# A change to a kernel

A Trainium2 kernel in raw Bass. Each change is traced through the code before it is run; then its result is given, and at the end why.

## The inputs

From the reference program:

~~~python
kernel_name = 'mk_gnn_preln_d1_gnn_r8_8f3944'
_drawn_inputs = setup_inputs
def setup_inputs(seed: int=0):
    np.random.seed(seed)
    _w = jnp.asarray
    def _rec_inputs():
        import jax
        import jax.numpy as jnp
        _gk = jax.random.key(seed)
        x = -0.0003929 + 0.9999 * jax.random.normal(jax.random.fold_in(_gk, 1), (1250, 512), jnp.float32)
        src = jax.random.randint(jax.random.fold_in(_gk, 2), (40000,), 0, 1250, jnp.int32)
        dst = jnp.minimum((1250 * jax.random.uniform(jax.random.fold_in(_gk, 3), (40000,)) ** 2.0).astype(jnp.int32), 9999)
        _o = jnp.argsort(dst, stable=True)
        src = src[_o]
        dst = dst[_o]
        return (x, src, dst)
    x, src, dst = _rec_inputs()
    def _L0_gnn_setup():
        import jax, jax.numpy as jnp
        import numpy as np
        N_NODES = 4096
        N_EDGES = 32768
        D = 512
        NUM_EXPERTS = 4
        TOP_K = 2
        LAYERS = 2
        key = jax.random.key(seed)
        ks = jax.random.split(key, 8)
        x = jax.random.normal(ks[0], (N_NODES, D), dtype=jnp.float32)
        edge_index = jax.random.randint(ks[1], (2, N_EDGES), 0, N_NODES, dtype=jnp.int64)
        s = 1.0 / np.sqrt(D)
        gate_W = jax.random.uniform(ks[2], (D, NUM_EXPERTS), jnp.float32, -s, s)
        gate_b = jax.random.uniform(ks[3], (NUM_EXPERTS,), jnp.float32, -s, s)
        Wl = jax.random.uniform(ks[4], (NUM_EXPERTS, LAYERS, D, D), jnp.float32, -s, s)
        bl = jax.random.uniform(ks[5], (NUM_EXPERTS, LAYERS, D), jnp.float32, -s, s)
        Wr = jax.random.uniform(ks[6], (NUM_EXPERTS, LAYERS, D, D), jnp.float32, -s, s)
        return {'x': x, 'gate_W': gate_W, 'gate_b': gate_b, 'Wl': Wl, 'bl': bl, 'Wr': Wr, 'edge_index': edge_index}
    _L0_gnn_all = _L0_gnn_setup()
    _L0_gnn_in = {k: v for k, v in _L0_gnn_all.items() if k in ('gate_W', 'gate_b', 'Wl', 'bl', 'Wr')}
    del _L0_gnn_all
    return {'x': x, 'src': src, 'dst': dst, 'L0_gnn_gate_W': _L0_gnn_in['gate_W'], 'L0_gnn_gate_b': _L0_gnn_in['gate_b'], 'L0_gnn_Wl': _L0_gnn_in['Wl'], 'L0_gnn_bl': _L0_gnn_in['bl'], 'L0_gnn_Wr': _L0_gnn_in['Wr']}
def setup_inputs(seed=0):
    import zlib
    import numpy as np
    out = dict(_drawn_inputs(seed))
    spreads = {}
    factors = {'L0_gnn_gate_b': 4.584, 'L0_gnn_bl': 6.056}
    for name, (base, spread) in spreads.items():
        noise = np.random.default_rng([zlib.crc32(name.encode()), seed]).standard_normal(out[name].shape)
        drawn = base * np.exp(spread * noise) if base else spread * noise
        out[name] = jnp.asarray(drawn.astype(out[name].dtype))
    for name, factor in factors.items():
        out[name] = (out[name] * factor).astype(out[name].dtype)
    return out
~~~

## The kernel

This version passes the check below. Parts that the changes do not touch are left out, as marked.

~~~python
from contextlib import ExitStack
import concourse.bass as bass
from concourse import mybir
ALU = mybir.AluOpType
ACT = mybir.ActivationFunctionType
AX = mybir.AxisListType
F32 = mybir.dt.float32
F16 = mybir.dt.float16
F8 = mybir.dt.float8e4
I32 = mybir.dt.int32
U8 = mybir.dt.uint8
P = 128
WIN = 48
CREDIT = 1
ACT_B = 4
SLOTS = 4
HSCALE = 1024.0
YSCALE = 2.0 ** -24
EXP1 = 1 << 23
TINY = 2.0 ** -60
def sage_moe_kernel(nc, x, src, dst, gate_W, gate_b, Wl, bl, Wr, out):
    N, D = x.shape
    E, L = Wl.shape[0], Wl.shape[1]
    NE = src.shape[0]
    FC = D // P
    NT = (N + P - 1) // P
    ROWS = [min(P, N - t * P) for t in range(NT)]
    TAIL = ROWS[-1]
    CH = 5
    EP = 125
    EG = CH * EP
    G = NE // EG
    assert G * EG == NE and G == 64 and G % SLOTS == 0
    AW = NT * WIN
    assert AW <= 512
    NWIN = (N + WIN - 1) // WIN
    CW = 1300
    assert CW >= N - 1 + WIN and CW >= NWIN * WIN
    NC = [(0, 417), (417, 417), (834, 416)]
    NCW = 417
    L0 = FC * len(NC)
    RING = L0 + NT
    assert RING - SLOTS >= L0 and L0 % 2 == 0 and NT % 2 == 0
    with ExitStack() as ctx:
# ... lines 45 to 50 left out
        ring = [psum(f"ring{i}", [P, 512]) for i in range(SLOTS)]
        ps_z = [psum(f"ps_z{i}", [P, 512]) for i in range(2)]
        ps_a = [psum(f"ps_a{i}", [P, 512]) for i in range(2)]
        C = sb("C", [P, NT * CW], F16)
        C_rest = sb("C_rest", [P, NT * CW], F8)
# ... lines 56 to 59 left out
        W16b = sb("W16b", [P, 2, 2, FC, D], F16)
        Wb16 = sb("Wb16", [P, 2, 2, FC, P], F16)
        wrA = sb("wrA", [P, E * FC], F32)
        ones32 = sb("ones32", [P, 1], F32)
        wbmax = sb("wbmax", [P, 2], F32)
        bsc = sb("bsc", [P, 2, 4], F32)
        hbound = sb("hbound", [P, E], F32)
        nslo_c = sb("nslo_c", [EP, CH, G], F32)
        W32 = sb("W32", [P, 2, FC * D], F32)
# ... lines 69 to 71 left out
        inv_bc = sb("inv_bc", [P, N], F32)
        bias1 = sb("bias1", [P, D], F32)
        zt = sb("zt", [P, 3, D], F32)
        ident = sb("ident", [P, P], F32)
# ... lines 76 to 78 left out
        minmax = sb("minmax", [G, 2], F32)
# ... lines 80 to 90 left out
        gW = sb("gW", [P, FC, E], F32)
        gb = sb("gb", [P, E], F32)
        logit = sb("logit", [P, NT, E], F32)
# ... lines 94 to 99 left out
        inv_col = sb("inv_col", [P, NT], F32)
        inv_s = sb("inv_s", [P, NT], F32)
        b_rows = sb("b_rows", [E * FC, P], F32)
        b0T = sb("b0T", [P, E * FC], F32)
        bmax = sb("bmax", [P, E], F32)
        bmaxA = sb("bmaxA", [P, E], F32)
# ... lines 106 to 108 left out
        sc = sb("sc", [P, 16], F32)
# ... lines 110 to 112 left out
        hotB = W16b.ap().rearrange("p a b c d -> p (a b c d)")[0:EP, 0:SLOTS * CH * P].rearrange(
            "p (u c b) -> p u c b", u=SLOTS, c=CH)
        Wst = W32.ap()[:, 1, 0:2 * FC * P].rearrange("p (s w) -> p s w", s=2)
        w32_flat = W32.ap().rearrange("p a b -> p (a b)")
        def edge_tmp(k):
# ... lines 118 to 140 stand in the diff
        r_in = [sem(f"r_in{k}") for k in range(len(NC))]
        NB = E * FC
        x_in = [sem(f"x_in{j}") for j in range(NT // 2)]
        x_rows = x.rearrange("(o n) d -> o n d", o=1)
# ... lines 145 to 151 left out
        def _(sp):
            sp.dma_start(dst_i.bitcast(I32), dst.rearrange("(g e) -> g e", e=EG)).then_inc(S["dst_in"], 16)
            sp.dma_start(src_i.bitcast(I32), src.rearrange("(g e) -> g e", e=EG)).then_inc(S["src_in"], 16)
            for j in range(NT // 2):
# ... lines 156 to 159 left out
                else:
                    sp.dma_start(acc[:, t, :], x[t * P:(t + 1) * P, :]).then_inc(x_in[j], 16)
                    sp.dma_start(acc[0:TAIL, t + 1, :], x[(t + 1) * P:N, :]).then_inc(x_in[j], 16)
            sp.dma_start(gW[:], gate_W.rearrange("(c p) e -> p c e", p=P)).then_inc(S["consts_in"], 16)
            sp.dma_start(gb[:], gate_b.partition_broadcast(P)).then_inc(S["consts_in"], 16)
            for e in range(E):
                sp.dma_start(b_rows[e * FC:(e + 1) * FC, :], bl[e, 0, :].rearrange("(c p) -> c p", p=P)
                             ).then_inc(S["consts_in"], 16)
            def load_block(b):
                e, c = b // FC, b % FC
                if b >= 2:
                    sp.wait_ge(S["wb_lo"], b - 1)
# ... lines 172 to 185 left out
            with sp.Fori(0, E) as e:
                for i in range(L0):
                    c, k, w = i // len(NC), i % len(NC), NC[i % len(NC)][1]
                    if i == 0:
                        sp.wait_ge(S["tile_done"], CREDIT + e * NT)
                        sp.dma_start(bias1[:], bl[bass.ds(e, 1), 1, :].rearrange("a d -> (a d)"
                                                                                 ).partition_broadcast(P)
                                     ).then_inc(S["b1_in"], 16)
                    if i >= len(NC):
                        sp.wait_ge(S["l0_sum"], e * L0 + i - len(NC) + 1)
                    sp.dma_start(zt[:, k, 0:w], R_dram[bass.ds(e, 1), c, k, :, 0:w].rearrange("o p n -> (o p) n")
                                 ).then_inc(r_in[k], 16)
            for t in range(NT):
                sp.wait_ge(S["tile_done"], CREDIT + (E - 1) * NT + t + 1)
                sp.dma_start(out[t * P:t * P + ROWS[t], :], acc[0:ROWS[t], t, :]).then_inc(S["out_done"], 16)
            sp.wait_ge(S["out_done"], 16 * NT)
        @block.gpsimd
        def _(pool):
            nc.gpsimd.memset(ident[:], 0.0).then_inc(S["ident_ready"], 1)
# ... lines 205 to 209 left out
            def wait_and_load(q):
                if q == 0:
                    pool.wait_ge(S["edges_T"], 1)
                else:
                    pool.wait_ge(S["Whi_ready"], q)
                    pool.wait_ge(S["Wlo_ready"], q)
                if q == 1:
                    pool.wait_ge(S["wb_lo"], NB)
                pool.dma_start(W32v[:, 0], Wl_q[q]).then_inc(S["w_in"], 16)
                if q % 2 == 1:
                    pool.dma_start(W32v[:, 1], Wr_q[q]).then_inc(S["w_in"], 16)
            def all_max(q):
                pool.wait_ge(S["wmax_ready"], q + 1)
# ... lines 223 to 241 stand in the diff
                r = ROWS[t]
                act.wait_ge(S["xn_ready"], t + 1)
                nc.scalar.activation(y[0:r, 0, t, :], zt[0:r, t % 3, :], ACT.Relu).then_inc(S["h16hi_ready"], 1)
            def high_parts_T(t):
                r = ROWS[t]
                act.wait_ge(S["hT_ps"], t + 1)
# ... lines 248 to 258 stand in the diff
                    nc.scalar.activation(W16a[:, 0, :, :].rearrange("p c d -> p (c d)"), W32[:, 0, :],
                                         ACT.Copy, scale=sc[:, 0:1]).then_inc(S["Whi_ready"], 1)
# ... lines 261 to 270 stand in the diff
                act.wait_ge(r_stored[k], 16 * (b + 1))
                nc.scalar.activation(tmp32[:, k, 0:w], ps_r[k][:, 0:w], ACT.Copy, scale=bsc[:, s, 1:2]
                                     ).then_inc(S["r_evac"], 1)
            def source_rows(u, g):
                act.wait_ge(S["counted"], g + 1)
                for c in range(ACT_B):
                    nc.scalar.activation(absB[:, u % 2, c, :], iota16[0:EP, 0:P], ACT.Abs,
                                         bias=nslo_c[:, c, bass.ds(g, 1)]).then_inc(S["absB_ready"], 1)
                act.wait_ge(S["absB_ready"], ACT_B * (g + 1))
                nc.scalar.activation(hotB[:, u, 0:ACT_B, :], absB[:, u % 2, :, :], ACT.Relu, scale=-1.0,
                                     bias=ones32[0:EP, :]).then_inc(S["hotB_ready"], 1)
            def block(b, s, rows, last):
                for u in range(SLOTS):
# ... lines 284 to 287 left out
                    if u == 2 and not last:
                        block_hi(b + 1, 1 - s)
            def blocks(rows):
                with act.Fori(0, NB // 2 - 1) as i:
                    block(i * 2, 0, rows, False)
# ... lines 293 to 299 stand in the diff
            with act.If(need_slow == 0):
                source_rows(0, 0)
                source_rows(1, 1)
                blocks(True)
            with act.Else():
                blocks(False)
            for i in range(L0):
# ... lines 307 to 313 stand in the diff
                nc.scalar.activation(aT[:, 0, c, n0:n0 + w], tmp32[:, k, 0:w], ACT.Copy
                                     ).then_inc(S["agg0_hi"], 1)
            def expert(e, last):
                for i in range(L0):
                    c, k, (n0, w) = i // len(NC), i % len(NC), NC[i % len(NC)]
                    if i == 0:
                        act.wait_ge(S["t_ready"], CREDIT + e * NT)
                        split_hi(e * 2 + 1, 1)
                    act.wait_ge(S["l0_sum"], e * L0 + i + 1)
                    nc.scalar.activation(h1T[:, 0, c, n0:n0 + w], tmp32[:, k, 0:w], ACT.Relu,
                                         bias=bs[:, c:c + 1], scale=sc[:, 6:7]).then_inc(S["l0_hi"], 1)
                    act.wait_ge(S["l0_hi"], e * L0 + i + 1)
                    nc.scalar.activation(tmp32[:, k, 0:w], tmp32[:, k, 0:w], ACT.Relu,
                                         bias=bs[:, c:c + 1], scale=sc[:, 6:7]).then_inc(S["l0_out"], 1)
                for t in range(NT):
                    i, r = L0 + t, ROWS[t]
                    act.wait_ge(S["ring_full"], L0 + e * RING + i + 1)
                    nc.scalar.activation(y[0:r, 0, t, :], ring[i % SLOTS][0:r, :], ACT.Copy, scale=YSCALE
                                         ).then_inc(S["y_hi"], 1)
                for t in range(NT):
                    r = ROWS[t]
                    act.wait_ge(S["t_ready"], CREDIT + e * NT + t + 1)
                    nc.scalar.activation(zt[0:r, t % 3, :], zt[0:r, t % 3, :], ACT.Relu,
                                         scale=gate_now[0:r, t:t + 1]).then_inc(S["relu_ready"], 1)
# ... lines 338 to 342 left out
        def slow_columns(dve, V, w):
            def then(ins, k):
                ins.then_inc(S["slow_evac"], 1)
                dve.wait_ge(S["slow_evac"], w * 6 + k)
# ... lines 347 to 358 left out
        def _(dve):
            chain = [0]
            def link(ins):
                chain[0] += 1
                ins.then_inc(S["dve"], 1)
                dve.wait_ge(S["dve"], chain[0])
            V = nc.vector
            for k, n in enumerate(("y_lo", "t_ready", "tile_done", "z_read", "slow_read")):
# ... lines 367 to 369 left out
            V.memset(done_mark[:, 9:10], 0.0).then_inc(S["r_evac"], len(NC))
            for k in range(len(NC)):
                V.memset(done_mark[:, 10 + k:11 + k], 0.0).then_inc(r_stored[k], 16)
            V.memset(ones32[:], 1.0)
            V.memset(ones16[:], 1.0)
            V.memset(mv[:], 1.0)
            V.memset(logit[:], 0.0)
# ... lines 377 to 394 stand in the diff
            V.tensor_copy(row[0:EP, 1, :], ring[3][0:EP, G:2 * G])
            V.tensor_copy(dst_c, pc[0])
            V.tensor_copy(shi_c, pc[1])
            V.tensor_scalar(nslo_c[:], pc[2], -1.0, None, ALU.mult).then_inc(S["nslo_ready"], 1)
            link(V.tensor_copy(slo_c, pc[2]))
# ... lines 400 to 406 left out
            link(V.tensor_tensor(chk[:, 2, 0:G - 3], mx[:, 0:G - 3], mn[:, 3:G], ALU.subtract))
            V.tensor_reduce(chk3[:, 0:1], chk[:, 0, :], AX.X, ALU.max)
            V.tensor_reduce(chk3[:, 1:2], chk[:, 1, 0:G - 1], AX.X, ALU.max)
            link(V.tensor_reduce(chk3[:, 2:3], chk[:, 2, 0:G - 3], AX.X, ALU.max))
            V.tensor_scalar(chk3[:, 3:4], chk3[:, 0:1], float(WIN), None, ALU.is_ge)
            V.tensor_scalar(chk3[:, 4:5], chk3[:, 1:2], 0.0, None, ALU.is_gt)
# ... lines 413 to 424 stand in the diff
            link(ins)
            V.tensor_scalar(rs[:, 0, :], mv[:, :, 1], 1e-5, None, ALU.add).then_inc(S["bn_done"], 1)
            dve.wait_ge(S["sqrt_done"], 1)
            link(V.reciprocal(rs[:, 2, :], rs[:, 1, :]))
            link(V.tensor_tensor(rs[:, 3, :], rs[:, 2, :], rs[:, 2, :], ALU.mult))
            link(V.tensor_tensor(rs[:, 3, :], rs[:, 3, :], rs[:, 0, :], ALU.mult))
# ... lines 431 to 433 left out
            def normalize(t):
                r = ROWS[t]
                if t >= 3:
                    dve.wait_ge(S["hT_ps"], t - 2)
                    dve.wait_ge(S["h16lo_ready"], t - 2)
                V.tensor_scalar(zt[0:r, t % 3, :], acc[0:r, t, :], mv[0:r, t, 0:1], rs[0:r, 2, t:t + 1],
                                ALU.subtract, ALU.mult).then_inc(S["xn_ready"], 1)
            def low_parts(t):
                r = ROWS[t]
                dve.wait_ge(S["h16hi_ready"], t + 1)
                V.scalar_tensor_tensor(out=y[0:r, 1, t, :], in0=zt[0:r, t % 3, :], scalar=0.0,
                                       in1=y[0:r, 0, t, :], op0=ALU.max, op1=ALU.subtract
                                       ).then_inc(S["h16lo_ready"], 1)
            def low_parts_T(t):
                r = ROWS[t]
# ... lines 449 to 456 stand in the diff
                    low_parts_T(t - 1)
# ... lines 458 to 473 stand in the diff
                                apply_absolute_value=True).then_inc(S["wmax_ready"], 1)
                dve.wait_ge(S["wmax_all"], q + 1)
            sci = sc.ap().bitcast(I32)
            def power(then, top, s_at, inv_at, mid):
                then(V.tensor_scalar(sci[:, mid:mid + 1], sci[:, top:top + 1], 0x7F800000, None, ALU.bitwise_and))
                V.tensor_scalar(sci[:, inv_at:inv_at + 1], sci[:, mid:mid + 1], float(-14 * EXP1), None, ALU.add)
                then(V.tensor_scalar(sci[:, s_at:s_at + 1], sci[:, mid:mid + 1], -1.0, float(268 * EXP1),
                                     ALU.mult, ALU.add))
            def scales0(e, then):
# ... lines 483 to 486 left out
                power(then, 9, 7, 8, 13)
            def scales1(then):
                then(V.tensor_scalar(sc[:, 14:15], wmaxA[:], TINY, None, ALU.max))
                power(then, 14, 3, 4, 15)
            def w_low(layer):
                if layer == 0:
# ... lines 493 to 525 stand in the diff
                for c in range(CH):
                    ins = V.tensor_scalar(hotA[:, u, c, :], iota16[0:EP, :], cols[:, c, bass.ds(gi, 1)], None,
                                    ALU.is_equal)
                    if c >= first_b:
                        ins = V.tensor_scalar(hotB[:, u, c, :], iota16[0:EP, 0:P],
                                              slo_c[:, c, bass.ds(gi, 1)], None, ALU.is_equal)
# ... lines 532 to 563 left out
            def b_loads(b):
                return blocks.loads
            with dve.If(need_slow == 0):
                one_hots(0, 0, col_c).then_inc(S["hot_ready"], 1)
                one_hots(1, 1, col_c).then_inc(S["hot_ready"], 1)
                blocks(True)
                dve.wait_ge(S["added"], SLOTS + G)
            with dve.Else():
                with dve.Fori(0, NWIN) as w:
                    slow_columns(dve, V, w)
                    V.memset(done_mark[:, 1:2], 0.0)
                    with dve.Fori(0, G) as g:
                        one_hots(0, g, col_c, 0).then_inc(S["slow_hot"], 1)
                        dve.wait_ge(S["slow_counted"], w * G + g + 1)
                    pw = ring[0][:, 0:AW].rearrange("p (t n) -> p t n", n=WIN)
                    V.tensor_copy(near16, pw).then_inc(S["slow_evac"], 1)
                    dve.wait_ge(S["slow_evac"], w * 6 + 5)
                    V.tensor_copy(C3[:, :, bass.ds(w * WIN, WIN)], near16)
                    V.tensor_tensor(rest8, pw, near16, ALU.subtract, saturate=False).then_inc(S["slow_evac"], 1)
                    dve.wait_ge(S["slow_evac"], w * 6 + 6)
                    V.tensor_copy(R3[:, :, bass.ds(w * WIN, WIN)].bitcast(U8), rest8.bitcast(U8)
                                  ).then_inc(S["slow_read"], 1)
# ... lines 586 to 591 stand in the diff
                link(V.reciprocal(inv_bc[:, n0:n0 + w], inv_bc[:, n0:n0 + w]))
                V.scalar_tensor_tensor(out=inv_bc[:, n0:n0 + w], in0=ps_r[k][:, 0:w], scalar=0.0,
                                       in1=inv_bc[:, n0:n0 + w], op0=ALU.is_gt, op1=ALU.mult
                                       ).then_inc(S["inv_ready"], 1)
            dve.wait_ge(S["inv_ready"], len(NC))
            w_max(0, 1, 1)
            link(V.tensor_reduce(hbound[:], wrA[:].rearrange("p (e c) -> p e c", c=FC), AX.X, ALU.max))
            dve.wait_ge(S["bmax_all"], 1)
# ... lines 600 to 605 left out
            def gates_before_exp():
# ... lines 607 to 616 left out
                V.tensor_tensor(logit[:], logit[:], gmax[:].to_broadcast([P, NT, E]), ALU.subtract
                                ).then_inc(S["gates_done"], 1)
                link(V.tensor_scalar(wins[:], wins[:], float(E - 2), None, ALU.is_ge))
            def gates_after_exp():
                dve.wait_ge(S["exp_done"], 1)
# ... lines 622 to 625 left out
            def agg0_low(i):
                c, k, (n0, w) = i // len(NC), i % len(NC), NC[i % len(NC)]
                dve.wait_ge(S["agg0_hi"], i + 1)
                V.tensor_tensor(aT[:, 1, c, n0:n0 + w], tmp32[:, k, 0:w], aT[:, 0, c, n0:n0 + w],
                                ALU.subtract).then_inc(S["agg0_lo"], 1)
            for i in range(L0):
# ... lines 632 to 639 stand in the diff
                V.tensor_tensor(tmp32[:, i % 3, 0:w], ring[i % SLOTS][:, 0:w], inv_bc[:, n0:n0 + w], ALU.mult
                                ).then_inc(S["agg0_scaled"], 1)
                if i >= 1:
                    agg0_low(i - 1)
# ... lines 644 to 654 stand in the diff
            agg0_low(L0 - 1)
            base = chain[0]
            PER = 1 + 1 + 6 + 3
            def expert(e, last):
                cnt = [0]
                def step(ins):
                    cnt[0] += 1
                    ins.then_inc(S["dve"], 1)
# ... lines 663 to 669 left out
                def l0_low(i):
                    c, k, (n0, w) = i // len(NC), i % len(NC), NC[i % len(NC)]
                    dve.wait_ge(S["l0_out"], e * L0 + i + 1)
                    V.tensor_tensor(h1T[:, 1, c, n0:n0 + w], tmp32[:, k, 0:w], h1T[:, 0, c, n0:n0 + w],
                                    ALU.subtract).then_inc(S["l0_lo"], 1)
                for i in range(L0):
                    c, k, w = i // len(NC), i % len(NC), NC[i % len(NC)][1]
                    dve.wait_ge(S["ring_full"], L0 + e * RING + i + 1)
                    dve.wait_ge(r_in[k], 16 * (e * FC + c + 1))
                    if i >= 3:
                        dve.wait_ge(S["l0_lo"], e * L0 + i - 2)
                    V.scalar_tensor_tensor(out=tmp32[:, k, 0:w], in0=ring[i % SLOTS][:, 0:w], scalar=sc[:, 10:11],
                                           in1=zt[:, k, 0:w], op0=ALU.mult, op1=ALU.add).then_inc(S["l0_sum"], 1)
                    if i >= 1:
# ... lines 684 to 690 stand in the diff
                    dve.wait_ge(S["y_hi"], e * NT + t + 1)
                    V.scalar_tensor_tensor(out=y[0:r, 1, t, :], in0=ring[i % SLOTS][0:r, :], scalar=YSCALE,
                                           in1=y[0:r, 0, t, :], op0=ALU.mult, op1=ALU.subtract
                                           ).then_inc(S["y_lo"], 1)
                dve.wait_ge(S["b1_in"], 16 * e + 16)
                def add_tile(t):
                    r = ROWS[t]
                    dve.wait_ge(S["relu_ready"], e * NT + t + 1)
                    V.tensor_tensor(acc[0:r, t, :], acc[0:r, t, :], zt[0:r, t % 3, :], ALU.add
                                    ).then_inc(S["tile_done"], 1)
                for t in range(NT):
                    r = ROWS[t]
                    dve.wait_ge(S["z_full"], e * NT + t + 1)
                    dve.wait_ge(S["tile_done"], CREDIT + e * NT + max(t - 2, 0))
                    V.scalar_tensor_tensor(out=zt[0:r, t % 3, :], in0=ps_z[t % 2][0:r, :],
                                           scalar=sc[0:r, 5:6], in1=bias1[0:r, :], op0=ALU.mult, op1=ALU.add
                                           ).then_inc(S["z_read"], 1)
                    dve.wait_ge(S["z_read"], CREDIT + e * NT + t + 1)
                    dve.wait_ge(S["a_full"], e * NT + t + 1)
                    V.scalar_tensor_tensor(out=zt[0:r, t % 3, :], in0=ps_a[t % 2][0:r, :],
                                           scalar=inv_s[0:r, t:t + 1], in1=zt[0:r, t % 3, :],
                                           op0=ALU.mult, op1=ALU.add).then_inc(S["t_ready"], 1)
# ... lines 713 to 718 left out
                    if t == 2 and not last:
                        dve.wait_ge(S["Whi_ready"], e * 2 + 3)
                        w_low(0).then_inc(S["Wlo_ready"], 1)
# ... lines 722 to 727 left out
            with dve.Fori(0, E - 1) as e:
                expert(e, False)
            expert(E - 1, True)
        @block.tensor
        def _(pe):
# ... lines 733 to 738 stand in the diff
            T.transpose(ring[3][0:EP, 0:G], mm_bc[:, 0, :], ident[0:G, 0:G])
# ... lines 740 to 752 stand in the diff
                if t >= 2:
                    pe.wait_ge(S["hThi_ready"], t - 1)
                for c in range(FC):
# ... lines 756 to 764 stand in the diff
                for c in range(CH):
                    mm = T.matmul(ring[u][:, 0:AW], hotB[:, u, c, :], hotA[:, u, c, :],
                                  start=(start and c == 0), stop=(stop and c == CH - 1))
                return mm
            PAIRS = ((0, 0), (0, 1), (1, 0))
            def r_product(b, s, k):
                n0, w = NC[k]
                if k == 0:
                    pe.wait_ge(S["wb_lo"], b + 1)
                pe.wait_ge(S["r_evac"], b * len(NC) + k + 1)
                n = 0
                for f in range(FC):
                    for a, h in PAIRS:
                        mm = T.matmul(ps_r[k][:, 0:w], Wb16[:, s, a, f, :], hT[:, h, f, n0:n0 + w],
                                      start=(n == 0), stop=(n == 3 * FC - 1))
                        n += 1
                mm.then_inc(S["r_full"], 1)
            def pe_block(b, s, counts):
                for u in range(SLOTS):
                    if counts:
                        pe.wait_ge(S["hot_ready"], b * SLOTS + u + 1)
                        pe.wait_ge(S["hotB_ready"], b * SLOTS + u + 1)
                        pe.wait_ge(S["added"], b * SLOTS + u + 1)
                        count(u, True, True).then_inc(S["counted"], 1)
                    if u >= 1:
                        r_product(b, s, u - 1)
            def pe_blocks(counts):
                with pe.Fori(0, NB // 2) as i:
# ... lines 793 to 799 stand in the diff
                with pe.Fori(0, NWIN) as w:
                    pe.wait_ge(S["slow_read"], CREDIT + w)
                    pe.wait_ge(S["slow_hot"], w * G + 1)
                    count(0, True, False).then_inc(S["slow_counted"], 1)
                    with pe.Fori(1, G - 1) as g:
                        pe.wait_ge(S["slow_hot"], w * G + g + 1)
                        count(0, False, False).then_inc(S["slow_counted"], 1)
                    pe.wait_ge(S["slow_hot"], (w + 1) * G)
# ... lines 808 to 811 left out
            pe.wait_ge(S["r_evac"], len(NC) * (NB + 1))
            for k, (n0, w) in enumerate(NC):
                T.matmul(ps_r[k][:, 0:w], ones16[:], C3[:, 0, n0:n0 + w], start=True, stop=False)
                with pe.If(need_slow != 0):
                    for t in range(NT):
                        T.matmul(ps_r[k][:, 0:w], ones16[0:ROWS[t], :], R3[0:ROWS[t], t, n0:n0 + w],
                                 start=False, stop=False)
                for t in range(1, NT):
                    mm = T.matmul(ps_r[k][:, 0:w], ones16[0:ROWS[t], :], C3[0:ROWS[t], t, n0:n0 + w],
                                  start=False, stop=(t == NT - 1))
                mm.then_inc(S["deg_ps"], 1)
# ... lines 823 to 829 stand in the diff
            for i in range(L0):
                c, (n0, w) = i // len(NC), NC[i % len(NC)]
                if i == SLOTS:
                    inverse_columns()
# ... lines 834 to 845 left out
                for t in range(1, NT):
                    part(0, t, C3, False, False)
                    mm = part(1, t, C3, False, t == NT - 1)
                mm.then_inc(S["ring_full"], 1)
# ... lines 850 to 858 stand in the diff
                    for k in range(FC):
                        for a, b in PAIRS:
                            mm = T.matmul(ring[i % SLOTS][:, 0:w], W16a[:, a, k, c * P:(c + 1) * P],
                                          aT[:, b, k, n0:n0 + w], start=(n == 0), stop=(n == 3 * FC - 1))
                            n += 1
                    mm.then_inc(S["ring_full"], 1)
                pe.wait_ge(S["Wlo_ready"], e * 2 + 2)
                for t in range(NT):
                    i, r = L0 + t, ROWS[t]
                    ready = L0 - sum(n0 >= t * P + r for n0, _ in NC)
                    pe.wait_ge(S["l0_lo"], e * L0 + ready)
                    if t < SLOTS:
                        pe.wait_ge(S["l0_sum"], e * L0 + i - SLOTS + 1)
                    else:
                        pe.wait_ge(S["y_lo"], CREDIT + e * NT + t - SLOTS + 1)
                    n = 0
                    for k in range(FC):
                        for a, b in PAIRS:
                            mm = T.matmul(ring[i % SLOTS][0:r, :], h1T[:, b, k, t * P:t * P + r],
                                          W16b[:, a, 0, k, :], start=(n == 0), stop=(n == 3 * FC - 1))
                            n += 1
                    mm.then_inc(S["ring_full"], 1)
                for t in range(NT):
                    r = ROWS[t]
                    if t < 2:
                        pe.wait_ge(S["t_ready"], CREDIT + e * NT)
                    else:
                        pe.wait_ge(S["z_read"], CREDIT + e * NT + t - 1)
                    n = 0
                    for k in range(FC):
                        for a, b in PAIRS:
                            mm = T.matmul(ps_z[t % 2][0:r, :], h1T[:, b, k, t * P:t * P + r],
# ... lines 891 to 907 left out
                    for s in range(1, NT):
                        part(0, s, C3, False, False)
                        mm = part(1, s, C3, False, s == NT - 1)
# ... lines 911 to 933 left out
~~~

## The check

Each version is built for the chip and then run in the instruction-level simulator with its race detector on. The run must end, and the outputs must be finite and agree with the reference within bounds. A version can fail by a data race, a semaphore race, a deadlock, NaN or inf, wrong values, a read of memory that it has not written, or a refusal by the build. The simulator fills memory that was never written with NaN and refuses most reads of bytes that still belong to an earlier tile.

## Change 1, to the kernel above

~~~diff
--- before.py
+++ after.py
@@ -118,23 +118,26 @@
             return w32_flat[0:G, k * EG:(k + 1) * EG]
         dst_i, src_i, dst_f, shi_f, slo_f = (edge_tmp(k) for k in range(5))
         shi_i = edge_tmp(5)
+        slo_i = zt.ap().rearrange("p a d -> p (a d)")[0:G, 512:512 + EG]
         mm_bc = w32_flat[0:G, 6 * EG:6 * EG + 2 * EP].rearrange("p (k e) -> p k e", k=2)
         hT32 = h1T.ap().rearrange("p a c n -> p (a c n)").bitcast(F32).rearrange("p (c n) -> p c n", c=FC)
         absB = zt.ap()[0:EP, 0, 0:ACT_B * P].bitcast(F16).rearrange("p (s c b) -> p s c b", s=2, c=ACT_B)
         near16 = zt.ap()[:, 1, 0:AW // 2].bitcast(F16).rearrange("p (t n) -> p t n", n=WIN)
         rest8 = zt.ap()[:, 2, 0:AW // 4].bitcast(F8).rearrange("p (t n) -> p t n", n=WIN)
         R_dram = nc.dram_tensor("R_dram", [E, FC, len(NC), P, NCW], F32, kind="Internal").ap()
+        gT = C_rest.ap().bitcast(F32)[0:E, 0:N]
+        LG, IC = 64, 256
         C3 = C.ap().rearrange("p (t n) -> p t n", t=NT)
         R3 = C_rest.ap().rearrange("p (t n) -> p t n", t=NT)
-        names = ("dst_in src_in consts_in w_in b1_in out_done edges_split edges_T win_ready"
+        names = ("dst_in src_in consts_in w_in b1_in out_done edges_split edges_T  edges_cast shi_int slo_int"
                  " ident_ready iota_ready iotas_cast C_zero ones_ready flag_ready dve"
                  " bn_done sqrt_done h1_scale_ready xn_ready h16hi_ready h16lo_ready hT_ps hT32_ready hThi_ready hTlo_ready"
-                 " gates_ps b0_ps b0_ready exp_done gates_done"
+                 " gates_ps gT_ready logits_ps b0_ps b0_ready exp_done gates_done"
                  " hot_ready counted added slow_hot slow_counted slow_read slow_evac C_ready"
                  " deg_ps inv_ready invcol_ps invcol_ready"
                  " ring_full agg0_scaled agg0_hi agg0_lo"
                  " wmax_ready wmax_all scale_ready Whi_ready Wlo_ready"
-                 " l0_sum l0_hi l0_out l0_lo wbmax_ready wbmax_all wb_scale wb_hi wb_lo wchain r_full r_evac hotB_ready nslo_ready absB_ready logits_read y_hi y_lo z_full a_full z_read t_ready relu_ready tile_done bmax_ready bmax_all").split()
+                 " l0_sum l0_hi l0_out l0_lo wbmax_ready wbmax_all wb_scale wb_hi wb_lo wchain r_full r_evac hotB_ready nslo_ready absB_ready y_hi y_lo z_full a_full z_read t_ready relu_ready tile_done bmax_ready bmax_all").split()
         S = {n: sem(n) for n in names}
         wst_in = [sem(f"wst_in{k}") for k in range(2)]
         r_stored = [sem(f"r_stored{k}") for k in range(len(NC))]
@@ -223,19 +226,30 @@
                 nc.gpsimd.partition_all_reduce(wmaxA[:], wmax[:], P, bass.bass_isa.ReduceOp.max
                                                ).then_inc(S["wmax_all"], 1)
             wait_and_load(0)
-            pool.wait_ge(S["bmax_ready"], 1)
-            nc.gpsimd.partition_all_reduce(bmaxA[:], bmax[:], P, bass.bass_isa.ReduceOp.max
-                                           ).then_inc(S["bmax_all"], 1)
             for b in range(NB):
                 pool.wait_ge(S["wbmax_ready"], b + 1)
                 nc.gpsimd.partition_all_reduce(wrA[:, b:b + 1], wbmax[:, b % 2:b % 2 + 1], P,
                                                bass.bass_isa.ReduceOp.max).then_inc(S["wbmax_all"], 1)
+            pool.wait_ge(S["bmax_ready"], 1)
+            nc.gpsimd.partition_all_reduce(bmaxA[:], bmax[:], P, bass.bass_isa.ReduceOp.max
+                                           ).then_inc(S["bmax_all"], 1)
             all_max(0)
             for q in range(1, QN):
                 wait_and_load(q)
                 all_max(q)
         @block.scalar
         def _(act):
+            def block_hi(b, s):
+                act.wait_ge(S["wb_scale"], b + 1)
+                nc.scalar.activation(Wb16[:, s, 0, :, :].rearrange("p c m -> p (c m)"), Wst[:, s, :], ACT.Copy,
+                                     scale=bsc[:, s, 0:1]).then_inc(S["wb_hi"], 1)
+            act.wait_ge(S["dst_in"], 16)
+            nc.scalar.activation(dst_f, dst_i.bitcast(I32), ACT.Copy).then_inc(S["edges_cast"], 1)
+            act.wait_ge(S["shi_int"], 1)
+            nc.scalar.activation(shi_f, shi_i.bitcast(I32), ACT.Copy).then_inc(S["edges_cast"], 1)
+            act.wait_ge(S["slo_int"], 1)
+            nc.scalar.activation(slo_f, slo_i.bitcast(I32), ACT.Copy).then_inc(S["edges_cast"], 1)
+            block_hi(0, 0)
             act.wait_ge(S["bn_done"], 1)
             nc.scalar.activation(rs[:, 1, :], rs[:, 0, :], ACT.Sqrt).then_inc(S["sqrt_done"], 1)
             def high_parts(t):
@@ -248,11 +262,17 @@
                 pv = ps_z[t % 2][:, :].rearrange("p (c n) -> p c n", c=FC)[:, :, 0:r]
                 nc.scalar.activation(hT32[:, :, t * P:t * P + r], pv, ACT.Relu).then_inc(S["hT32_ready"], 1)
                 nc.scalar.activation(hT[:, 0, :, t * P:t * P + r], pv, ACT.Relu).then_inc(S["hThi_ready"], 1)
+            def gates_out(k):
+                n0, w = NC[k]
+                act.wait_ge(S["gates_ps"], k + 1)
+                nc.scalar.activation(gT[:, n0:n0 + w], ring[k][0:E, 0:w], ACT.Copy).then_inc(S["gT_ready"], 1)
             high_parts(0)
             for t in range(NT):
                 if t + 1 < NT:
                     high_parts(t + 1)
                 high_parts_T(t)
+            for k in range(len(NC)):
+                gates_out(k)
             def split_hi(q, l):
                 act.wait_ge(S["scale_ready"], q + 1)
                 if l == 0:
@@ -261,10 +281,6 @@
                 else:
                     nc.scalar.activation(W16b[:, 0, :, :, :].rearrange("p a c d -> p (a c d)"), w32_flat,
                                          ACT.Copy, scale=sc[:, 3:4]).then_inc(S["Whi_ready"], 1)
-            def block_hi(b, s):
-                act.wait_ge(S["wb_scale"], b + 1)
-                nc.scalar.activation(Wb16[:, s, 0, :, :].rearrange("p c m -> p (c m)"), Wst[:, s, :], ACT.Copy,
-                                     scale=bsc[:, s, 0:1]).then_inc(S["wb_hi"], 1)
             def r_out(b, s, k):
                 w = NC[k][1]
                 act.wait_ge(S["r_full"], b * len(NC) + k + 1)
@@ -293,7 +309,6 @@
                     block(i * 2 + 1, 1, rows, False)
                 block(NB - 2, 0, rows, False)
                 block(NB - 1, 1, rows, True)
-            block_hi(0, 0)
             act.wait_ge(S["flag_ready"], 1)
             act.wait_ge(S["nslo_ready"], 1)
             need_slow = act.value_load(flag_i[:], min_val=0, max_val=1)
@@ -307,7 +322,7 @@
                 c, k, (n0, w) = i // len(NC), i % len(NC), NC[i % len(NC)]
                 if i == 3:
                     split_hi(0, 0)
-                if i == 7:
+                if i == 6:
                     act.wait_ge(S["gates_done"], 1)
                     nc.scalar.activation(logit[:], logit[:], ACT.Exp).then_inc(S["exp_done"], 1)
                 act.wait_ge(S["agg0_scaled"], i + 1)
@@ -377,18 +392,18 @@
             V.memset(inv_col[:], 0.0).then_inc(S["ones_ready"], 1)
             dve.wait_ge(S["iota_ready"], 1)
             V.tensor_copy(iota16[:], iota_i).then_inc(S["iotas_cast"], 1)
-            dve.wait_ge(S["dst_in"], 16)
-            link(V.tensor_copy(dst_f, dst_i.bitcast(I32)))
+            dve.wait_ge(S["src_in"], 16)
+            V.tensor_scalar(shi_i.bitcast(I32), src_i.bitcast(I32), 7, None, ALU.logical_shift_right
+                            ).then_inc(S["shi_int"], 1)
+            V.tensor_scalar(slo_i.bitcast(I32), src_i.bitcast(I32), P - 1, None, ALU.bitwise_and
+                            ).then_inc(S["slo_int"], 1)
+            link(V.memset(mm_bc, 0.0))
+            dve.wait_ge(S["edges_cast"], 1)
             V.tensor_reduce(minmax[:, 0:1], dst_f, AX.X, ALU.min)
             link(V.tensor_reduce(minmax[:, 1:2], dst_f, AX.X, ALU.max))
-            dve.wait_ge(S["src_in"], 16)
-            link(V.tensor_scalar(shi_i.bitcast(I32), src_i.bitcast(I32), 7, None, ALU.logical_shift_right))
-            link(V.tensor_copy(shi_f, shi_i.bitcast(I32)))
-            link(V.tensor_scalar(shi_i.bitcast(I32), src_i.bitcast(I32), P - 1, None, ALU.bitwise_and))
-            link(V.memset(mm_bc, 0.0))
             V.tensor_scalar(mm_bc[:, 0, :], mm_bc[:, 0, :], minmax[:, 0:1], None, ALU.add)
-            V.tensor_scalar(mm_bc[:, 1, :], mm_bc[:, 1, :], minmax[:, 1:2], None, ALU.add)
-            V.tensor_copy(slo_f, shi_i.bitcast(I32)).then_inc(S["edges_split"], 1)
+            V.tensor_scalar(mm_bc[:, 1, :], mm_bc[:, 1, :], minmax[:, 1:2], None, ALU.add
+                            ).then_inc(S["edges_split"], 1)
             dve.wait_ge(S["edges_T"], 1)
             pc = [ring[k][0:EP, 0:CH * G].rearrange("p (c g) -> p c g", c=CH) for k in range(3)]
             V.tensor_copy(row[0:EP, 0, :], ring[3][0:EP, 0:G])
@@ -413,12 +428,35 @@
             link(V.tensor_scalar(chk3[:, 5:6], chk3[:, 2:3], 0.0, None, ALU.is_ge))
             link(V.tensor_reduce(chk3[:, 6:7], chk3[:, 3:6], AX.X, ALU.max))
             V.tensor_copy(flag_i[:], chk3[:, 6:7]).then_inc(S["flag_ready"], 1)
+            def block_max(b, s, loads):
+                dve.wait_ge(wst_in[s], 16 * loads)
+                V.tensor_reduce(wbmax[:, s:s + 1], Wst[:, s, :], AX.X, ALU.max, apply_absolute_value=True
+                                ).then_inc(S["wbmax_ready"], 1)
+            bsi = bsc.ap().bitcast(I32)
+            def block_scale(b, s):
+                def then(ins, k):
+                    ins.then_inc(S["wchain"], 1)
+                    dve.wait_ge(S["wchain"], b * 2 + k)
+                dve.wait_ge(S["wbmax_all"], b + 1)
+                then(V.tensor_scalar(bsc[:, s, 2:3], wrA[:, bass.ds(b, 1)], TINY, None, ALU.max), 1)
+                then(V.tensor_scalar(bsi[:, s, 3:4], bsi[:, s, 2:3], 0x7F800000, None, ALU.bitwise_and), 2)
+                V.tensor_scalar(bsi[:, s, 1:2], bsi[:, s, 3:4], float(-24 * EXP1), None, ALU.add)
+                V.tensor_scalar(bsi[:, s, 0:1], bsi[:, s, 3:4], -1.0, float(268 * EXP1), ALU.mult, ALU.add
+                                ).then_inc(S["wb_scale"], 1)
+                dve.wait_ge(S["wb_scale"], b + 1)
+            def block_low(b, s):
+                dve.wait_ge(S["wb_hi"], b + 1)
+                V.scalar_tensor_tensor(out=Wb16[:, s, 1, :, :].rearrange("p c m -> p (c m)"), in0=Wst[:, s, :],
+                                       scalar=bsc[:, s, 0:1], in1=Wb16[:, s, 0, :, :].rearrange("p c m -> p (c m)"),
+                                       op0=ALU.mult, op1=ALU.subtract).then_inc(S["wb_lo"], 1)
+            block_max(0, 0, 1)
             for t in range(NT):
                 r = ROWS[t]
                 if t % 2 == 0:
                     dve.wait_ge(x_in[t // 2], 16 if ROWS[t + 1] == P else 32)
                 ins = V.bn_stats(stats[0:r, t, :], acc[0:r, t, :])
             link(ins)
+            block_scale(0, 0)
             for t in range(NT):
                 r = ROWS[t]
                 ins = V.bn_aggr(mv[0:r, t, :], stats[0:r, t, :])
@@ -449,8 +487,10 @@
                 dve.wait_ge(S["hThi_ready"], t + 1)
                 V.tensor_tensor(hT[:, 1, :, t * P:t * P + r], hT32[:, :, t * P:t * P + r],
                                 hT[:, 0, :, t * P:t * P + r], ALU.subtract).then_inc(S["hTlo_ready"], 1)
+            dve.wait_ge(S["edges_cast"], 3)
             for t in range(3):
                 normalize(t)
+            block_low(0, 0)
             for t in range(NT):
                 low_parts(t)
                 if t >= 1:
@@ -458,16 +498,6 @@
                 if t + 3 < NT:
                     normalize(t + 3)
             low_parts_T(NT - 1)
-            dve.wait_ge(S["b0_ps"], 1)
-            link(V.tensor_copy(b0T[:], ps_a[1][:, 0:E * FC]))
-            V.tensor_reduce(bmax[:], b0T[:].rearrange("p (e c) -> p e c", c=FC), AX.X, ALU.max,
-                            apply_absolute_value=True).then_inc(S["bmax_ready"], 1)
-            dve.wait_ge(S["gates_ps"], 1)
-            pg = ps_a[0][:, 0:NT * E].rearrange("p (t e) -> p t e", e=E)
-            V.tensor_scalar(logit[:, 0:NT - 1, :], pg[:, 0:NT - 1, :], 1.0 / HSCALE, None, ALU.mult)
-            V.tensor_scalar(logit[0:TAIL, NT - 1, :], pg[0:TAIL, NT - 1, :], 1.0 / HSCALE, None, ALU.mult
-                            ).then_inc(S["logits_read"], 1)
-            dve.wait_ge(S["logits_read"], 1)
             def w_max(q, loads, halves):
                 dve.wait_ge(S["w_in"], 16 * loads)
                 V.tensor_reduce(wmax[:], w32_flat if halves == 2 else W32[:, 0, :], AX.X, ALU.max,
@@ -493,33 +523,10 @@
                     return V.scalar_tensor_tensor(
                         out=W16a[:, 1, :, :].rearrange("p c d -> p (c d)"), in0=W32[:, 0, :], scalar=sc[:, 0:1],
                         in1=W16a[:, 0, :, :].rearrange("p c d -> p (c d)"), op0=ALU.mult, op1=ALU.subtract)
+                m = layer - 1
                 return V.scalar_tensor_tensor(
-                    out=W16b[:, 1, :, :, :].rearrange("p a c d -> p (a c d)"), in0=w32_flat, scalar=sc[:, 3:4],
-                    in1=W16b[:, 0, :, :, :].rearrange("p a c d -> p (a c d)"), op0=ALU.mult, op1=ALU.subtract)
-            def block_max(b, s, loads):
-                dve.wait_ge(wst_in[s], 16 * loads)
-                V.tensor_reduce(wbmax[:, s:s + 1], Wst[:, s, :], AX.X, ALU.max, apply_absolute_value=True
-                                ).then_inc(S["wbmax_ready"], 1)
-            bsi = bsc.ap().bitcast(I32)
-            def block_scale(b, s):
-                def then(ins, k):
-                    ins.then_inc(S["wchain"], 1)
-                    dve.wait_ge(S["wchain"], b * 2 + k)
-                dve.wait_ge(S["wbmax_all"], b + 1)
-                then(V.tensor_scalar(bsc[:, s, 2:3], wrA[:, bass.ds(b, 1)], TINY, None, ALU.max), 1)
-                then(V.tensor_scalar(bsi[:, s, 3:4], bsi[:, s, 2:3], 0x7F800000, None, ALU.bitwise_and), 2)
-                V.tensor_scalar(bsi[:, s, 1:2], bsi[:, s, 3:4], float(-24 * EXP1), None, ALU.add)
-                V.tensor_scalar(bsi[:, s, 0:1], bsi[:, s, 3:4], -1.0, float(268 * EXP1), ALU.mult, ALU.add
-                                ).then_inc(S["wb_scale"], 1)
-                dve.wait_ge(S["wb_scale"], b + 1)
-            def block_low(b, s):
-                dve.wait_ge(S["wb_hi"], b + 1)
-                V.scalar_tensor_tensor(out=Wb16[:, s, 1, :, :].rearrange("p c m -> p (c m)"), in0=Wst[:, s, :],
-                                       scalar=bsc[:, s, 0:1], in1=Wb16[:, s, 0, :, :].rearrange("p c m -> p (c m)"),
-                                       op0=ALU.mult, op1=ALU.subtract).then_inc(S["wb_lo"], 1)
-            block_max(0, 0, 1)
-            block_scale(0, 0)
-            block_low(0, 0)
+                    out=W16b[:, 1, m, :, :].rearrange("p c d -> p (c d)"), in0=W32[:, m, :], scalar=sc[:, 3:4],
+                    in1=W16b[:, 0, m, :, :].rearrange("p c d -> p (c d)"), op0=ALU.mult, op1=ALU.subtract)
             dve.wait_ge(S["C_zero"], 1)
             need_slow = dve.value_load(flag_i[:], min_val=0, max_val=1)
             def one_hots(u, gi, cols, first_b=ACT_B):
@@ -586,6 +593,14 @@
                 dve.wait_ge(S["slow_read"], CREDIT + NWIN)
                 blocks(False)
             V.memset(done_mark[:, 0:1], 0.0).then_inc(S["C_ready"], 1)
+            dve.wait_ge(S["b0_ps"], 1)
+            link(V.tensor_copy(b0T[:], ps_a[1][:, 0:E * FC]))
+            V.tensor_reduce(bmax[:], b0T[:].rearrange("p (e c) -> p e c", c=FC), AX.X, ALU.max,
+                            apply_absolute_value=True).then_inc(S["bmax_ready"], 1)
+            dve.wait_ge(S["logits_ps"], 1)
+            pg = ps_a[1][:, LG:LG + NT * E].rearrange("p (t e) -> p t e", e=E)
+            V.tensor_scalar(logit[:, 0:NT - 1, :], pg[:, 0:NT - 1, :], 1.0 / HSCALE, None, ALU.mult)
+            link(V.tensor_scalar(logit[0:TAIL, NT - 1, :], pg[0:TAIL, NT - 1, :], 1.0 / HSCALE, None, ALU.mult))
             for k, (n0, w) in enumerate(NC):
                 dve.wait_ge(S["deg_ps"], k + 1)
                 link(V.tensor_scalar(inv_bc[:, n0:n0 + w], ps_r[k][:, 0:w], 1.0, None, ALU.max))
@@ -632,8 +647,8 @@
                 c, (n0, w) = i // len(NC), NC[i % len(NC)]
                 if i == SLOTS:
                     dve.wait_ge(S["invcol_ps"], 1)
-                    V.tensor_copy(inv_col[:, 0:NT - 1], ps_a[1][:, 0:NT - 1])
-                    link(V.tensor_copy(inv_col[0:TAIL, NT - 1:NT], ps_a[1][0:TAIL, NT - 1:NT]))
+                    V.tensor_copy(inv_col[:, 0:NT - 1], ps_a[1][:, IC:IC + NT - 1])
+                    link(V.tensor_copy(inv_col[0:TAIL, NT - 1:NT], ps_a[1][0:TAIL, IC + NT - 1:IC + NT]))
                 dve.wait_ge(S["ring_full"], i + 1)
                 if i >= 3:
                     dve.wait_ge(S["agg0_lo"], i - 2)
@@ -644,11 +659,11 @@
                 if i == 3:
                     dve.wait_ge(S["Whi_ready"], 1)
                     w_low(0).then_inc(S["Wlo_ready"], 1)
-                if i == 6:
+                if i == 5:
                     gates_before_exp()
-                if i == 8:
+                if i == 7:
                     gates_after_exp()
-                if i == L0 - 1:
+                if i == 9:
                     w_max(1, 3, 2)
                     scales1(link)
                     V.memset(done_mark[:, 14:15], 0.0).then_inc(S["scale_ready"], 1)
@@ -684,7 +699,9 @@
                         l0_low(i - 1)
                     if i == 2:
                         dve.wait_ge(S["Whi_ready"], e * 2 + 2)
-                        w_low(1).then_inc(S["Wlo_ready"], 1)
+                        w_low(1)
+                    if i == 5:
+                        w_low(2).then_inc(S["Wlo_ready"], 1)
                 l0_low(L0 - 1)
                 for t in range(NT):
                     i, r = L0 + t, ROWS[t]
@@ -733,6 +750,7 @@
             T = nc.tensor
             pe.wait_ge(S["ident_ready"], 2)
             pe.wait_ge(S["edges_split"], 1)
+            pe.wait_ge(S["edges_cast"], 3)
             for k, v in enumerate((dst_f, shi_f, slo_f)):
                 for c in range(CH):
                     T.transpose(ring[k][0:EP, c * G:(c + 1) * G], v[:, c * EP:(c + 1) * EP], ident[0:G, 0:G])
@@ -740,13 +758,12 @@
             T.transpose(ring[3][0:EP, G:2 * G], mm_bc[:, 1, :], ident[0:G, 0:G]).then_inc(S["edges_T"], 1)
             pe.wait_ge(S["consts_in"], 16 * (2 + E))
             T.transpose(ps_a[1][:, 0:E * FC], b_rows[:], ident[0:E * FC, 0:E * FC]).then_inc(S["b0_ps"], 1)
-            def gates(t):
-                r = ROWS[t]
-                pe.wait_ge(S["hT32_ready"], t + 1)
+            def gates(k):
+                n0, w = NC[k]
                 for c in range(FC):
-                    mm = T.matmul(ps_a[0][0:r, t * E:(t + 1) * E], hT32[:, c, t * P:t * P + r], gW[:, c, :],
+                    mm = T.matmul(ring[k][0:E, 0:w], gW[:, c, :], hT32[:, c, n0:n0 + w],
                                   start=(c == 0), stop=(c == FC - 1))
-                return mm
+                mm.then_inc(S["gates_ps"], 1)
             for t in range(NT):
                 r = ROWS[t]
                 pe.wait_ge(S["xn_ready"], t + 1)
@@ -756,9 +773,17 @@
                     mm = T.transpose(ps_z[t % 2][:, c * P:c * P + r], zt[0:r, t % 3, c * P:(c + 1) * P],
                                      ident[0:r, 0:r])
                 mm.then_inc(S["hT_ps"], 1)
-                if t >= 1:
-                    gates(t - 1)
-            gates(NT - 1).then_inc(S["gates_ps"], 1)
+                for k, (n0, w) in enumerate(NC):
+                    if (n0 + w - 1) // P == t - 1:
+                        pe.wait_ge(S["hT32_ready"], t)
+                        gates(k)
+            pe.wait_ge(S["hT32_ready"], NT)
+            gates(len(NC) - 1)
+            pe.wait_ge(S["gT_ready"], len(NC))
+            for t in range(NT):
+                mm = T.transpose(ps_a[1][0:ROWS[t], LG + t * E:LG + (t + 1) * E], gT[:, t * P:t * P + ROWS[t]],
+                                 ident[0:E, 0:E])
+            mm.then_inc(S["logits_ps"], 1)
             pe.wait_ge(S["flag_ready"], 1)
             need_slow = pe.value_load(flag_i[:], min_val=0, max_val=1)
             def count(u, start, stop):
@@ -793,7 +818,6 @@
                     pe_block(i * 2, 0, counts)
                     pe_block(i * 2 + 1, 1, counts)
             pe.wait_ge(S["hTlo_ready"], NT)
-            pe.wait_ge(S["logits_read"], 1)
             with pe.If(need_slow == 0):
                 pe_blocks(True)
             with pe.Else():
@@ -823,7 +847,7 @@
             def inverse_columns():
                 pe.wait_ge(S["inv_ready"], len(NC))
                 for t in range(NT):
-                    mm = T.matmul(ps_a[1][0:ROWS[t], t:t + 1], inv_bc[0:1, t * P:t * P + ROWS[t]],
+                    mm = T.matmul(ps_a[1][0:ROWS[t], IC + t:IC + t + 1], inv_bc[0:1, t * P:t * P + ROWS[t]],
                                   ident[0:1, 0:1], start=True, stop=True)
                 mm.then_inc(S["invcol_ps"], 1)
             pe.wait_ge(S["h16lo_ready"], NT)
@@ -850,9 +874,10 @@
             def expert(e, last):
                 pe.wait_ge(S["Wlo_ready"], e * 2 + 1)
                 pe.wait_ge(S["y_lo"], CREDIT + e * NT)
-                pe.wait_ge(S["agg0_lo"], L0)
                 for i in range(L0):
                     c, (n0, w) = i // len(NC), NC[i % len(NC)]
+                    if i < len(NC):
+                        pe.wait_ge(S["agg0_lo"], L0 - len(NC) + i + 1)
                     if i >= SLOTS:
                         pe.wait_ge(S["l0_sum"], e * L0 + i - SLOTS + 1)
                     n = 0
~~~

### Trace

1. The hunks, in order.
 - Declarations: `slo_i` in `zt` flat 512:1137, `gT` in `C_rest`, `LG`/`IC` columns, five new semaphores, and `logits_read` dropped.
 - Pool: the `bmax` reduce moves behind the `NB` loop.
 - ACT: three edge casts and `block_hi(0, 0)` come first. `gates_out` is added after the tile loop. The old `block_hi(0, 0)` before `flag_ready` goes. The exp moves to i=6.
 - DVE: integer splits post `shi_int`/`slo_int`. `block_max`, `block_scale` and `block_low` for block 0 move up among the norms. The b0 and logit reads move behind `C_ready`. The inverse columns are read at `IC`. The gates move to i=5 and 7, and `w_max(1,3,2)` to i=9. `w_low(1)` is split in two.
 - PE: waits on the casts, transposed gates into `ring[k]`, logit transposes into `ps_a[1]`, `inverse_columns` at `IC`, finer `agg0_lo` waits.

2. Edge casts. Is the integer data complete, and are the slots disjoint? `edge_tmp(k)` covers k*625 to k*625+625, so `shi_i` is 3125:3750 and `mm_bc` is 3750:4000. ACT casts in FIFO order: dst at 1, shi at 2, slo at 3. DVE reads `dst_f` after `edges_cast` 1, and PE reads all three after 3. Values are below 2^24, so fp32 is exact. `slo_i` lies in `zt` rows 1 and 2; `normalize(1)` and `normalize(2)` overwrite it only after `dve.wait_ge(S["edges_cast"], 3)`. Closed.

3. Block 0 early. Can the chain DVE, Pool, DVE, ACT stall? `block_max(0,0,1)` needs `wst_in[0]` 16 and posts `wbmax_ready` 1. Pool reaches b=0 after `edges_T` and no longer needs `bmax_ready` first. `block_scale` then posts `wb_scale` 1, which frees ACT, and `bn_done` follows on DVE. `block_low` waits `wb_hi` 1, already reachable. The SP lines after the wait inside `load_block` are left out. On the printed lines there is no cycle. The later Pool order is bmax, then wmax; DVE posts `bmax_ready` before `w_max(0,1,1)`, so that also closes.

4. Gate products. `gates(0)` covers columns 0:417, last tile 3, issued at t=4 after `hT32_ready` 4. `gates(1)` ends at 833, tile 6, issued at t=7 after 7. `gates(2)` ends at 1249, after 10. Each output is [4, up to 417] fp32, within one 2 KiB bank. The last DVE read of the old `ring[0..2]` edge data is the linked `slo_c` copy, which precedes `xn_ready`. ACT reads `ring[k]` after `gates_ps` k+1; PE waits `gT_ready` 3 before `count` writes the ring. Closed.

5. `gT` occupies 5000 of the 13000 bytes per partition of `C_rest`, on partitions 0:4. The transposes take [4, r] with a 4x4 identity and write [r, 4] at 64..103 of `ps_a[1]`. The slow path writes `R3` only after `slow_counted`, which PE posts after those transposes, and the Trainium skill says matmuls complete in program order. The Pool lines that zero C, and the definition of `ps_r`, are left out; no fault is drawn from them.

6. `ps_a[1]` now holds b0 at 0:16, logits at 64:104 and inverse columns at 256:266. DVE reads the first two before posting `inv_ready`, and `inverse_columns` waits for `inv_ready` 3. No PE write meets those reads.

7. Aggregation loop. DVE at i=5 posts `gates_done`; ACT at i=6 runs the exp before `agg0_scaled` 7; DVE at i=7 waits `exp_done`. No cycle. At i=9, `w_in` 48 needs `Whi_ready` 1 and `Wlo_ready` 1, both from i=3. Closed.

8. Expert start. For i=0, 1, 2 PE waits `agg0_lo` 10, 11, 12. Chunk k is complete over c=0..3 at aggregation index 9+k, so the value 10+k is exact. `ring[0]` was last read at index 8, `ring[1]` at 9, `ring[2]` at 10, `ring[3]` at 11; all are covered. `w_low(2)` at i=5 posts `Wlo_ready` before PE needs e*2+2, and its predecessor retires first on the same FIFO engine.

9. Removed ACT wait. What else did the old `block_hi(0, 0)` order? Before the change ACT ran `act.wait_ge(S["wb_scale"], b + 1)` immediately before `flag_ready` and `source_rows`. DVE posted that `wb_scale` in `block_scale(0, 0)`, placed after the whole `low_parts` loop. So ACT entered `source_rows` with every DVE read of `zt` complete. Now `wb_scale` 1 is posted between `bn_stats` and `bn_aggr`, before any `normalize`.

10. What does `source_rows(0, 0)` write? `absB` is `zt.ap()[0:EP, 0, 0:ACT_B * P]`, fp32 columns 0:512 of slot 0 on partitions 0:125, viewed as fp16. Its half u%2=0 covers fp32 columns 0:256, and u=1 the rest. The last tile, t=9, uses slot 9 % 3 = 0 on rows 0:98. DVE `low_parts(9)` reads `in0=zt[0:r, t % 3, :]`. These are the same bytes.

11. Does another wait cover that pair? ACT's waits from `xn_ready` on, one by one.
 - `xn_ready` 10 comes from `normalize(9)`, issued at DVE loop t=6, before `low_parts(7..9)`.
 - `hT_ps` 10 comes from PE after `xn_ready` 10 and `hThi_ready`. It orders only the PE read of the slot.
 - `gates_ps` 3 comes from PE after `hT32_ready` 10, which is ACT's own.
 - `flag_ready` and `nslo_ready` were posted before the norms.
 - `counted` g+1 = 1 cannot be PE's first count, since that count waits `hotB_ready` 1, which ACT posts at the end of this same `source_rows`. It must be met by an initial credit. The credit line is left out; the visible credits stand at the start of the DVE program, and no printed line between `low_parts` and the first `one_hots` posts one.
 PE's `hTlo_ready` wait comes back to ACT only through later counts or `r_full`. No printed edge runs from `h16lo_ready` 10 to ACT.

12. Could timing hide it? DVE's `low_parts(9)` follows `h16hi_ready` 10, while ACT still does two `high_parts_T` and three `gates_out`, so DVE may well finish first and the values may be right. The race detector asks for an order, and elapsed time is not one. The inputs use sorted `dst`, so the fast branch with `source_rows` is the expected one.

13. Weighing. The casts, gate transposes, early block 0, split low parts and finer `agg0_lo` waits all close on printed lines. The one open pair on the fast branch is the ACT write of `absB` in `zt` slot 0 against the DVE read in `low_parts(9)`, whose only visible edge was the moved `wb_scale` wait. The remaining doubt is the left-out `counted` credit. The forecast is a data race on `zt`, ahead of any wrong value.

Verdict before the run: it fails with a data race (chance of passing: 21 in 100).

### Result

The version failed with a data race.

~~~text
RaceCondition: Single-core race (core 0)
WRITE(zt) without proper synchronization with prior op READ(zt) which is DVE instruction #104, but this WRITE is only synchronized with DVE instructions through #99.
Prior Instruction I-1431 : DVE TensorScalarPtr wait:S[h16hi_ready]>=10 out=[dt.float16@y_set+9728:[[10240, 98], [1, 512]]] in=[dt.float32@zt_set:[[1536, 98], [1, 512]], 0, dt.float16@y_set+4608:[[10240, 98], [1, 512]]] op0=AluOpType.max reverse0=False op1=AluOpType.subtract reverse1=False apply_transpose=False is_tensor_scalar_addr=False is_scalar_tensor_tensor=True is_tensor_tensor_scan=False negate_second_output=False  update:S[h16lo_ready]++1
Current Instruction I-494 : ACT Activation wait:S[counted]>=1 out=[dt.float16@zt_set:[[3072, 125], [1, 128]]] in=[dt.float16@iota16_set:[[480, 125], [1, 128]], dt.float32@nslo_c_set:[[320, 125], [1, 1]], 1, 0] func=ActivationFunctionType.Abs  update:S[absB_ready]++1
~~~

## Trying a fix

Steps 9 to 11 found it: I-494 is the first `absB` write in `source_rows(0, 0)`, and I-1431, DVE #104, is `low_parts(9)` reading slot 0. ACT is synchronized only through DVE #99. The repair must order ACT after `h16lo_ready` 10, needed only on the fast branch.

~~~diff
--- before.py
+++ after.py
@@ -314,4 +314,5 @@
             need_slow = act.value_load(flag_i[:], min_val=0, max_val=1)
             with act.If(need_slow == 0):
+                act.wait_ge(S["h16lo_ready"], NT)
                 source_rows(0, 0)
                 source_rows(1, 1)
~~~

`h16lo_ready` reaches 10 only when `low_parts(9)` completes, so every DVE read of `zt` in the norms precedes `absB`. That read needs `h16hi_ready` 10, which ACT posts before this wait, so no cycle arises. The slow branch reaches ACT through `hTlo_ready` and `r_full`. What remains is a second fault in later work, such as the reordered gates or the left-out lines; the printed waits there appear to close. Chance of passing: 83 in 100.

The patched version passed the check.

The run confirms that the `h16lo_ready` wait closes the reported pair, and the check finds no second fault behind it; the patched version was not run on a chip. The patch cures the fault: the order is real, and the posting instruction is the reported read itself. It gives up only the overlap of `source_rows` with the last low parts. The same wait before `act.If(need_slow == 0)` would also do, with order that the slow branch does not need.

## Why change 1 failed

An engine's write into a reused buffer needs a chain of waits or explicit drains that reaches past its last reader, on another engine too. In the passing kernel `block_hi(0, 0)` gave that chain, since its `wb_scale` 1 was posted after all `low_parts`.

On a chip the Trainium skill's overview calls unsynced access to the same memory a real hazard. A late DVE read would take fp16 debris into the low part; how often is not run.

The trace in hindsight. The forecast was right. Steps 9 to 11 decided it: the moved `wb_scale` post, the slot 0 overlap on 98 rows, and `xn_ready` 10 as ACT's last DVE edge. Step 11 rested on the left-out `counted` credit; the message still leaves ACT short of the read with that wait in place, so the doubt is settled. Steps 3 and 5 left open the SP lines after the wait in `load_block` and the Pool lines that zero C. The patched version passes with both untouched, so the check finds no fault there. Step 12's guess that the values may still be right was not run.

To carry over. When a wait or its posting instruction is moved earlier or removed, list every later read and write that relied on that edge, and recheck buffers aliased onto rotating slots against each slot's last reader.
